# A change to a kernel

A Trainium2 kernel in raw Bass. Each change is traced through the code before it is run; then its result is given, and at the end why.

## The inputs

From the reference program:

~~~python
kernel_name = 'mk_early_fusion_d2_tok_img768_r4_0912c6'
~~~

The reference program's inputs, by name, type and shape:

~~~text
x: float32 [32, 3, 64, 64]
txt: float32 [32, 77, 192]
L0_tok_W: float32 [192, 768]
L0_tok_b: float32 [192]
L0_attn_qkv_weight: float32 [576, 192]
L0_attn_qkv_bias: float32 [576]
L0_attn_proj_weight: float32 [192, 192]
L0_attn_proj_bias: float32 [192]
L0_ffn_gate_w: float32 [8, 192]
L0_ffn_shared_gate: float32 [2, 768, 192]
L0_ffn_shared_up: float32 [2, 768, 192]
L0_ffn_shared_down: float32 [2, 192, 768]
L0_ffn_routed_gate: float32 [8, 768, 192]
L0_ffn_routed_up: float32 [8, 768, 192]
L0_ffn_routed_down: float32 [8, 192, 768]
L1_attn_W_in: float32 [192, 1548]
L1_attn_conv_w: float32 [4, 1548]
L1_attn_theta_raw: float32 [1, 1, 12, 64, 1]
L1_attn_w_int_raw: float32 [1, 1, 6, 2, 64, 1]
L1_attn_decay_slopes: float32 [12]
L1_attn_score_scale: float32 [12]
L1_attn_score_bias: float32 [12]
L1_attn_phase_scale: float32 [12]
L1_attn_gated_norm_weight: float32 [1536]
L1_attn_W_readout: float32 [12, 128, 384]
L1_attn_W_gate: float32 [192, 1536]
L1_attn_W_out: float32 [2304, 192]
L1_ffn_ln1_g: float32 [192]
L1_ffn_ln1_b: float32 [192]
L1_ffn_qkv_w: float32 [576, 192]
L1_ffn_proj_w: float32 [192, 192]
L1_ffn_proj_b: float32 [192]
L1_ffn_ln2_g: float32 [192]
L1_ffn_ln2_b: float32 [192]
L1_ffn_gate_w: float32 [8, 192]
L1_ffn_gate_b: float32 [8]
L1_ffn_w1: float32 [8, 768, 192]
L1_ffn_b1: float32 [8, 768]
L1_ffn_w2: float32 [8, 192, 768]
L1_ffn_b2: float32 [8, 192]
~~~

## The kernel

This version passes the check below. Parts that the changes do not touch are left out, as marked.

~~~python
from contextlib import ExitStack, contextmanager
import numpy as np
import concourse.bass as bass
from concourse import mybir
F32 = mybir.dt.float32
BF16 = mybir.dt.bfloat16
I32 = mybir.dt.int32
ALU = mybir.AluOpType
ACT = mybir.ActivationFunctionType
X = mybir.AxisListType.X
ds = bass.ds
B, NP_, NTXT, D = 32, 16, 77, 192
L = NP_ + NTXT
T = B * L
TP = 124
TPG = 3
SPG = 4
GT = TP * TPG
G = T // GT
NTILE = T // TP
D1 = D - 128
KP = 768
HEADS, HD = 12, 16
HID, NE = 768, 8
IC = HID // 128
assert GT == SPG * L and G * GT == T
class Core:
# ... lines 28 to 30 left out
        self.H = self.sb(ctx, "H", [TP, NTILE * D])
        self.x0 = self.sb(ctx, "x0", [128, T])
        self.x1 = self.sb(ctx, "x1", [D1, T])
        self.ident = self.sb(ctx, "ident", [128, 128])
        self.ones_row = self.sb(ctx, "ones_row", [1, 128])
        self.eps5 = self.sb(ctx, "eps5", [128, 1])
        self.eps6 = self.sb(ctx, "eps6", [128, 1])
        self.PS = ctx.enter_context(nc.psum_tensor("PS", [128, 8, 512], F32))
    def sb(self, ctx, name, shape, dt=F32):
        return ctx.enter_context(self.nc.sbuf_tensor(name, shape, dt))
    def sem(self, ctx, name):
        self.sems.append(self.nc.alloc_semaphore(name))
        return self.sems[-1]
    @contextmanager
    def phase(self):
        self.sems = []
        with ExitStack() as ctx:
            yield ctx
        for sem in self.sems:
            self.nc.gpsimd.sem_clear(sem)
        self.nc.extend_free_semaphores([sem.num for sem in self.cleared])
        self.cleared = self.sems
def embed(k, a):
# ... lines 54 to 56 left out
    with k.phase() as ctx:
# ... lines 58 to 67 left out
        with nc.Block() as block:
            @block.sync
            def _(sp):
# ... lines 71 to 75 left out
                for m in range(NPT):
                    sp.wait_ge(ev, m + 1)
                    sp.dma_start(a["h0"][8 * m:8 * m + 8, 0:NP_, :], eo[:, m, :]).then_inc(joined, 16)
                sp.wait_ge(joined, 16 * (NPT + 1))
                sp.dma_start(k.H[:, :].rearrange("p (t d) -> p t d", d=D),
                             a["h0"].rearrange("b l d -> (b l) d").rearrange("(t p) d -> p t d", p=TP)).then_inc(h_in, 16)
                sp.wait_ge(h_in, 16)
            @block.vector
            def _(v):
                v.memset(k.ones_row[:, :], 1.0).then_inc(consts, 1)
                v.memset(k.eps5[:, :], 1e-5).then_inc(consts, 1)
                v.memset(k.eps6[:, :], 1e-6).then_inc(consts, 1)
            @block.tensor
            def _(pe):
                pe.wait_ge(loaded, 64)
                pe.wait_ge(consts, 3)
                for m in range(NPT):
                    for c in range(KC):
                        pe.matmul(k.PS[:, m, 0:D], xp[:, c, m * 128:(m + 1) * 128], wp[:, c, :],
                                  start=(c == 0), stop=False)
                    pe.matmul(k.PS[:, m, 0:D], k.ones_row[:, :], bp[:, :], start=False, stop=True).then_inc(mm, 1)
            @block.scalar
            def _(act):
                for m in range(NPT):
                    act.wait_ge(mm, m + 1)
                    act.activation(eo[:, m, :], k.PS[:, m, 0:D], ACT.Copy).then_inc(ev, 1)
def layernorm(k, tag, src, keep=None, gain=None):
    nc = k.nc
    with k.phase() as ctx:
# ... lines 105 to 118 left out
        with nc.Block() as block:
            if gain:
                @block.sync
                def _(sp):
                    for n, ap in enumerate(gain):
                        sp.dma_start(gb[0:128, n:n + 1], ap[0:128, :]).then_inc(gb_in, 16)
                        sp.dma_start(gb[0:D1, n + 2:n + 3], ap[128:D, :]).then_inc(gb_in, 16)
            @block.vector
            def _(v):
                with v.Fori(0, NTILE) as t:
                    v.bn_stats(st[:, ds(t * 6, 6)], src[:, ds(t * D, D)]).then_inc(stats, 1)
                v.wait_ge(stats, NTILE)
# ... lines 131 to 133 left out
                v.reciprocal(rs[:, :], sd[:, :]).then_inc(rs_ready, 1)
# ... lines 135 to 149 left out
            def _(pe):
                if keep is not None:
                    return
                pe.sem_inc(turned, 2)
# ... lines 154 to 164 left out
            def _(act):
                act.wait_ge(aggr, NTILE)
                act.activation(sd[:, :], mv[:, :].rearrange("p (t s) -> p t s", s=2)[:, :, 1], ACT.Sqrt,
                               bias=k.eps5[0:TP, :]).then_inc(sd_ready, 1)
                if keep is not None:
                    return
                act.sem_inc(ps_free, 2)
                if gain:
                    act.wait_ge(gb_in, 64)
                with act.Fori(0, G // 2) as i:
                    for half in range(2):
                        g = i * 2 + half
                        act.wait_ge(turned, g + 3)
                        for c, (dst, n) in enumerate(((k.x0, 128), (k.x1, D1))):
                            if gain:
                                ins = act.activation(dst[:, ds(g * GT, GT)], k.PS[0:n, 2 * half + c, 0:GT], ACT.Identity,
                                                     scale=gb[0:n, 2 * c:2 * c + 1], bias=gb[0:n, 2 * c + 1:2 * c + 2])
# ... lines 182 to 184 left out
def attention(k, tag, resid, w, proj, proj_b, qk_b=None, v_b=None, smooth=False):
    nc = k.nc
    NC = HEADS // 4
    WQK = 2 * NC * 128
    WC = WQK + D
    VA = HD + 1
    with k.phase() as ctx:
        w0 = k.sb(ctx, tag + "w0", [128, WC])
        w1 = k.sb(ctx, tag + "w1", [D1, WC])
        p0 = k.sb(ctx, tag + "p0", [128, D])
        p1 = k.sb(ctx, tag + "p1", [D1, D])
        pb = k.sb(ctx, tag + "pb", [1, D])
        qkb = k.sb(ctx, tag + "qkb", [128, 2 * NC])
        vb = k.sb(ctx, tag + "vb", [1, D])
        xg0 = k.sb(ctx, tag + "xg0", [128, GT])
        xg1 = k.sb(ctx, tag + "xg1", [D1, GT])
        qT = k.sb(ctx, tag + "qT", [128, NC, GT])
        kbd = k.sb(ctx, tag + "kbd", [128, NC, SPG, 4, L])
        vo = k.sb(ctx, tag + "vo", [L, 2, HEADS, VA])
        P = k.sb(ctx, tag + "P", [L, 2, NC, 4, L])
        PT = k.sb(ctx, tag + "PT", [L, 2, NC, 4, L])
        mx = k.sb(ctx, tag + "mx", [L, 2, NC, 4])
        rz = k.sb(ctx, tag + "rz", [L, 2, HEADS])
        o = k.sb(ctx, tag + "o", [L, 2, HEADS, HD])
        oT0 = k.sb(ctx, tag + "oT0", [128, GT])
# ... lines 210 to 221 stand in the diff
                         (p1[:, :], proj[128:D, :]), (pb[:, :], proj_b)]
                if qk_b is not None:
                    loads += [(qkb[:, :], qk_b), (vb[:, :], v_b)]
                for dst, src in loads:
                    sp.dma_start(dst, src).then_inc(s["w_in"], 16)
            n_loads = 7 if qk_b is not None else 5
            def ready(e):
                e.wait_ge(s["w_in"], 16 * n_loads)
                e.wait_ge(s["prep"], 3)
                if smooth:
                    e.wait_ge(s["smoothed"], 4)
            @block.gpsimd
            def _(po):
                po.memset(kbd[:, :, :, :, :], 0.0).then_inc(s["prep"], 1)
                for half in range(2):
# ... lines 237 to 250 stand in the diff
                        v.tensor_reduce(sm[0:n, c:c + 1], xx[:, :], X, ALU.max, apply_absolute_value=True).then_inc(s["smooth_max"], 1)
                        v.tensor_reduce(sm[0:n, 2 + c:3 + c], ww[:, :], X, ALU.max, apply_absolute_value=True).then_inc(s["smooth_max"], 1)
                    v.wait_ge(s["smooth_ln"], 4)
                    for c, n in enumerate((128, D1)):
                        v.tensor_scalar(sm[0:n, 6 + c:7 + c], sm[0:n, 6 + c:7 + c], -0.65, None, ALU.mult).then_inc(s["smooth_sum"], 1)
                    v.wait_ge(s["smooth_sum"], 2)
                    for c, n in enumerate((128, D1)):
                        v.scalar_tensor_tensor(sm[0:n, 8 + c:9 + c], sm[0:n, 4 + c:5 + c], 0.35, sm[0:n, 6 + c:7 + c],
                                               ALU.mult, ALU.add).then_inc(s["smooth_sum"], 1)
                    v.wait_ge(s["smooth_exp"], 2)
                    for c, n in enumerate((128, D1)):
                        v.tensor_scalar(sm[0:n, 10 + c:11 + c], sm[0:n, 10 + c:11 + c], 4.0 / 3.0, None, ALU.mult).then_inc(s["smooth_cs"], 1)
                    v.wait_ge(s["smooth_cs"], 2)
                    for c, n in enumerate((128, D1)):
                        v.tensor_scalar(sm[0:n, 12 + c:13 + c].bitcast(I32), sm[0:n, 10 + c:11 + c].bitcast(I32),
                                        -8388608, None, ALU.bitwise_and).then_inc(s["smooth_cs"], 1)
                    v.wait_ge(s["smooth_cs"], 4)
                    for c, n in enumerate((128, D1)):
                        v.reciprocal(sm[0:n, 14 + c:15 + c], sm[0:n, 12 + c:13 + c]).then_inc(s["smooth_inv"], 1)
                    v.wait_ge(s["smooth_inv"], 2)
                    for c, (xx, ww, n) in enumerate(((k.x0, w0, 128), (k.x1, w1, D1))):
# ... lines 272 to 278 stand in the diff
                            r = slice(32 * j, 32 * j + 32)
                            dst = kbd[r, c, :, j, :]
                            src = k.PS[r, TB + c, 0:GT].rearrange("p (s l) -> p s l", s=SPG)
                            if qk_b is not None:
                                ins = v.tensor_scalar(dst, src, qkb[r, NC + c:NC + c + 1], None, ALU.add)
# ... lines 284 to 322 stand in the diff
                    act.wait_ge(s["smooth_max"], 4)
                    for c, n in enumerate((128, D1)):
                        for q in (0, 2):
                            act.activation(sm[0:n, 4 + q + c:5 + q + c], sm[0:n, q + c:q + c + 1], ACT.Ln).then_inc(s["smooth_ln"], 1)
                    act.wait_ge(s["smooth_sum"], 4)
# ... lines 328 to 334 stand in the diff
                            ins = act.activation(qT[:, c, :], k.PS[:, SB + c, 0:GT], ACT.Identity, bias=qkb[:, c:c + 1])
                        else:
                            ins = act.activation(qT[:, c, :], k.PS[:, SB + c, 0:GT], ACT.Copy)
                        ins.then_inc(s["q_ev"], 1)
                    for c in range(NC):
                        act.wait_ge(s["qk_mm"], g * 2 * NC + NC + c + 1)
                        for j in (0, 1):
                            r = slice(32 * j, 32 * j + 32)
                            dst = kbd[r, c, :, j, :]
                            src = k.PS[r, TB + c, 0:GT].rearrange("p (s l) -> p s l", s=SPG)
                            if qk_b is not None:
                                ins = act.activation(dst, src, ACT.Identity, bias=qkb[r, NC + c:NC + c + 1])
# ... lines 347 to 439 stand in the diff
    with k.phase() as ctx:
        g0 = k.sb(ctx, tag + "g0", [128, 128])
        g1 = k.sb(ctx, tag + "g1", [D1, 128])
        gbias = k.sb(ctx, tag + "gbias", [128, 1])
        b2s = k.sb(ctx, tag + "b2s", [NE, D])
        lt = k.sb(ctx, tag + "lt", [128, GT])
        big = lambda n: k.sb(ctx, tag + n, [TP, NTILE, NE])
        lg, pr, key, cand, oh1, oh2, rank = (big(n) for n in ("lg", "pr", "key", "cand", "oh1", "oh2", "rank"))
        r1 = k.sb(ctx, tag + "r1", [TP, 8, NTILE])
        cwg = k.sb(ctx, tag + "cwg", [TP, TPG, NE])
        cwT = k.sb(ctx, tag + "cwT", [NE, GT])
        w_in = k.sem(ctx, tag + "w_in")
        lt_mm = k.sem(ctx, tag + "lt_mm")
        lt_ready = k.sem(ctx, tag + "lt_ready")
# ... lines 454 to 463 left out
        n_loads = 2 + (gate_b is not None) + (b2 is not None)
        with nc.Block() as block:
            @block.sync
            def _(sp):
                sp.dma_start(g0[:, :], gate[0:128, :]).then_inc(w_in, 16)
                sp.dma_start(g1[:, :], gate[128:D, :]).then_inc(w_in, 16)
                if gate_b is not None:
                    sp.dma_start(gbias[:, :], gate_b).then_inc(w_in, 16)
                if b2 is not None:
                    sp.dma_start(b2s[:, :], b2).then_inc(w_in, 16)
            @block.tensor
            def _(pe):
# ... lines 476 to 499 left out
            def _(act):
                act.wait_ge(w_in, 16 * n_loads)
                with act.Fori(0, G) as g:
# ... lines 503 to 506 left out
                    else:
                        act.activation(lt[:, :], k.PS[:, 0, 0:GT], ACT.Copy).then_inc(lt_ready, 1)
                    act.wait_ge(l_turned, g + 2)
                    act.activation(lg[:, ds(g * TPG, TPG), :], k.PS[0:TP, 1, 0:TPG * 128].rearrange("p (t e) -> p t e", e=128)[:, :, 0:NE], ACT.Copy).then_inc(l_ready, 1)
                act.wait_ge(shifted, 1)
                act.activation(pr[:, :, :], pr[:, :, :], ACT.Exp).then_inc(exp_ready, 1)
                if b2 is None:
                    return
                with act.Fori(0, G) as g:
                    act.wait_ge(cw_turned, g + 2)
                    act.wait_ge(b_mm, g + 1)
                    act.activation(cwT[:, :], k.PS[0:NE, 2, 0:GT], ACT.Copy).then_inc(cwT_ready, 1)
            @block.vector
            def _(v):
                for sem in (lt_ready, l_ready, l_turned, cw_turned, cwT_ready, b_added, b_mm):
                    v.sem_inc(sem, 1)
# ... lines 523 to 525 left out
                def after(ins):
                    nonlocal done
                    done += 1
                    ins.then_inc(step, 1)
                    v.wait_ge(step, done)
# ... lines 531 to 538 left out
                v.tensor_tensor(pr[:, :, :], lg[:, :, :], over(r1[:, 0, :]), ALU.subtract).then_inc(shifted, 1)
# ... lines 540 to 563 left out
                with v.Fori(0, G) as g:
                    v.wait_ge(cw_turned, g + 1)
                    v.tensor_copy(cwg[:, :, :], cwv[:, ds(g * TPG, TPG), 0:NE]).then_inc(cwg_ready, 1)
# ... lines 567 to 571 left out
def experts(k, tag, cw, n_exp, up, down, gated, b1=None):
# ... lines 573 to 579 left out
    with k.phase() as ctx:
# ... lines 581 to 606 left out
        y_added = k.sem(ctx, tag + "y_added")
        N_LOADS = 4
        with nc.Block() as block:
            @block.sync
            def _(sp):
                if b1 is not None:
                    sp.dma_start(b1s[:, :], b1).then_inc(b1_in, 16)
                with sp.Fori(0, n_exp) as e:
                    sp.wait_ge(w_split, e + 1)
                    sp.dma_start(f0[:, :], up[ds(e, 1), 0:128, :].rearrange("a p n -> (a p) n")).then_inc(w_in, 16)
                    sp.dma_start(f1[0:D1, :], up[ds(e, 1), 128:D, :].rearrange("a p n -> (a p) n")).then_inc(w_in, 16)
                    sp.dma_start(f1[D1:2 * D1, :], up[ds(e, 1), 128:D, :].rearrange("a p n -> (a p) n")).then_inc(w_in, 16)
                    sp.dma_start(fd[:, :].rearrange("p (c n) -> p c n", n=D),
                                 down[ds(e, 1), :, :].rearrange("a (c p) n -> p (a c) n", p=128)).then_inc(w_in, 16)
            @block.gpsimd
            def _(po):
# ... lines 623 to 636 left out
            def _(pe):
                pe.sem_inc(down_mm, NB)
                def first(h, n, c, g):
# ... lines 640 to 662 left out
                def group(h, g, ng, before):
                    for c in range(IC):
                        first(h, ng * IC + c, c, g)
                        if c >= LAG:
                            second(h, ng * IC + (c - LAG), c - LAG, ng)
                        elif before is not None:
                            second(before, (ng - 1) * IC + (c + IC - LAG), c + IC - LAG, ng - 1)
# ... lines 670 to 690 left out
            def _(act):
# ... lines 692 to 714 left out
            def _(v):
# ... lines 716 to 731 left out
                def add(e, g, ng):
                    v.wait_ge(down_mm, ng * IC + IC + NB)
                    for j in range(TPG):
                        t = g * TPG + j
                        r = k.H[:, ds(t * D, D)]
                        v.scalar_tensor_tensor(r, k.PS[0:TP, 4 + j, 0:D], cw[:, ds(t * n_exp + e, 1)], r,
                                               ALU.mult, ALU.add).then_inc(y_added, 1)
                def group(ng, before):
                    for c in range(IC):
                        if gated:
                            chunk(ng * IC + c, c)
                        if c == LAG - 1 and before is not None:
                            add(*before)
                        low(ng * IC + c, c)
# ... lines 746 to 763 left out
def memory_mixer(k, tag, a):
    nc = k.nc
    NWO = 3 * NKC
    with k.phase() as ctx:
# ... lines 768 to 802 left out
        BC, SS, RO, OB = 2, 3, 4, 6
        out_tile = lambda j: k.PS[0:TP, OB + j // 2, (j % 2) * D:(j % 2 + 1) * D]
        def after(e, sem, value):
            if not isinstance(value, int) or value > 0:
                e.wait_ge(s[sem], value)
        with nc.Block() as block:
            @block.sync
            def _(sp):
                for dst, src in ((wi0[:, :], a["mm_wi"][0:128, :]), (wi1[:, :], a["mm_wi"][128:D, :]),
                                 (cwt[:, :, :], a["mm_cw"]),
                                 (par[:, 0:3, :], a["mm_par"]), (hp[:, 0:3], a["mm_hp"]),
                                 (sel[:, :, :], a["c_sel"]), (tw[:, :], a["c_dist"]), (mask[:, :], a["c_mask"]),
                                 (mean[:, :], a["c_mean"]),
                                 (wg0[:, :], a["mm_wg"][0:128, :]), (wg1[:, :], a["mm_wg"][128:D, :])):
                    sp.dma_start(dst, src).then_inc(s["w_in"], 16)
                for dst, src in ((nw[:, :], a["mm_nw"]), (wr[:, :, :], a["mm_wr"]), (wo[:, :, :], a["mm_wo"])):
                    sp.dma_start(dst, src).then_inc(s["w_late"], 16)
            @block.tensor
            def _(pe):
# ... lines 822 to 839 left out
                def gate(g, c, i):
# ... lines 841 to 846 left out
                    hd = heads_of(c)[i]
# ... lines 848 to 856 left out
                def readout(g, c, i, q):
# ... lines 858 to 865 left out
                    hd = heads_of(c)[i]
# ... lines 867 to 940 left out
            def _(act):
# ... lines 942 to 1101 left out
            def _(v):
# ... lines 1103 to 1149 left out
                def phase(g, c):
                    i = g * NKC + c
                    v.wait_ge(s["abs_ready"], i + 1)
                    v.wait_ge(s["r_ready"], i + 1)
                    v.scalar_tensor_tensor(ab[:, :], ab[:, :], 1.0, r[:, c, :], ALU.add, ALU.mult).then_inc(s["newton"], 1)
                    v.wait_ge(s["newton"], i * 2 + 1)
                    v.scalar_tensor_tensor(ab[:, :], ab[:, :], 2.0, r[:, c, :], ALU.subtract, ALU.mult).then_inc(s["newton"], 1)
                    v.wait_ge(s["newton"], i * 2 + 2)
                    v.scalar_tensor_tensor(cs[:, c % 2, 1, :], z[:, 1 + c, :], par[:, 3, c:c + 1], ab[:, :], ALU.mult, ALU.mult).then_inc(s["phi_ready"], 1)
# ... lines 1159 to 1176 left out
                def values(g, c, i):
# ... lines 1178 to 1180 left out
                    v.scalar_tensor_tensor(y0[:, i, :], t0[:, i, :], 1.0, k.PS[:, RO + (3 * i) % 2, 0:GT], ALU.add, ALU.mult).then_inc(s["y_ready"], 1)
                def rest(g, c, i):
# ... lines 1183 to 1186 left out
                    v.scalar_tensor_tensor(y1[vr, c % 2, :], t1[vr, :], 1.0, k.PS[vr, RO + (3 * i + 2) % 2, 0:GT], ALU.add, ALU.mult).then_inc(s["y_ready"], 1)
                def add(g):
                    v.wait_ge(s["wo_mm"], (g + 1) * NWO + WO0)
                    for j in range(TPG):
                        h = k.H[:, ds((g * TPG + j) * D, D)]
                        ins = v.tensor_tensor(h, out_tile(j), h, ALU.add)
                    ins.then_inc(s["o_added"], 1)
                def norm(g):
                    v.wait_ge(s["rs_a"], g * 2 + 2)
                    v.scalar_tensor_tensor(rn[:, :], k.PS[:, SS, 0:GT], 1e-6, rq[:, :], ALU.add, ALU.mult).then_inc(s["rs_v"], 1)
                    v.wait_ge(s["rs_v"], g * 2 + 1)
                    v.tensor_tensor(rn[:, :], rn[:, :], rq[:, :], ALU.mult).then_inc(s["rs_v"], 1)
                    v.wait_ge(s["rs_v"], g * 2 + 2)
                    after(v, "hn_ready", g * KH)
                    v.scalar_tensor_tensor(rs[:, :], rn[:, :], 3.0, rq[:, :], ALU.subtract, ALU.mult).then_inc(s["rs_ready"], 1)
# ... lines 1202 to 1251 left out
            def _(po):
                po.wait_ge(s["w_late"], 16 * N_LATE)
                for hd in range(KH):
                    po.tensor_scalar(wr[:, hd, :], wr[:, hd, :], nw[:, hd:hd + 1], -0.5, ALU.mult, ALU.mult).then_inc(s["wr_scaled"], 1)
                po.tensor_scalar(wo[:, :, :], wo[:, :, :], 0.5, None, ALU.mult).then_inc(s["wo_scaled"], 1)
                def rotate(g, c):
# ... lines 1258 to 1260 left out
                    po.wait_ge(s["kvw_ready"], i + 1)
                    po.wait_ge(s["trig_ready"], i + 1)
                    po.tensor_tensor(ri[:, p, :, :], cs[:, p, :, :], kvw[:, p, :].unsqueeze(1).to_broadcast([128, 2, GT]), ALU.mult).then_inc(s["rot_ready"], 1)
                def products(g, c):
                    p = c % 2
                    i = g * NKC + c
                    po.wait_ge(s["run_ready"], i + 1)
                    after(po, "f_ready", i - 1)
                    if c % 2 == 0:
                        po.wait_ge(s["q_ready"], g * (2 * NQC) + (c + 2))
# ... lines 1271 to 1274 left out
                def gated(g, c):
                    po.wait_ge(s["f_ready"], g * NKC + c + 1)
                    po.wait_ge(s["g_ready"], g * KH + 2 * c + 2)
                    for i, hd in enumerate(heads_of(c)):
                        ins = po.tensor_tensor(f[:, hd, :], f[:, hd, :], sg[:, c % 2, i, :], ALU.mult)
                    ins.then_inc(s["h_ready"], 1)
                def normalise(g, c):
                    po.wait_ge(s["rs_ready"], g + 1)
                    for hd in heads_of(c):
                        po.tensor_tensor(f[:, hd, :], f[:, hd, :], rs[:, :], ALU.mult).then_inc(s["hn_ready"], 1)
                def round_of(B, C):
                    for t in range(NKC + 2):
                        if C is not None and t == 0:
                            normalise(C, 0)
                        if B is not None and t < NKC:
                            rotate(B, t)
                        if C is not None and t + 1 < NKC:
                            normalise(C, t + 1)
                        if B is not None and 1 <= t <= NKC:
                            products(B, t - 1)
                        if B is not None and t >= 2:
                            gated(B, t - 2)
                round_of(0, None)
                with po.Fori(1, G - 1) as g:
# ... lines 1299 to 1344 stand in the diff
        def _(v):
            v.tensor_tensor(k.H[:, :], k.H[:, :], k.Zr[:, :], ALU.add)
def store(k, out):
    nc = k.nc
    with k.phase() as ctx:
        stored = k.sem(ctx, "stored")
        with nc.Block() as block:
            @block.sync
            def _(sp):
                sp.dma_start(out.rearrange("b l d -> (b l) d").rearrange("(t p) d -> p t d", p=TP),
                             k.H[:, :].rearrange("p (t d) -> p t d", d=D)).then_inc(stored, 16)
                sp.wait_ge(stored, 16)
def layout(x):
    def col(v, n=1):
        return v.reshape(-1, n)
    def heads32(w):
        p = np.zeros((HEADS, 32) + w.shape[1:], w.dtype)
        p[:, 0:HD] = w.reshape((HEADS, HD) + w.shape[1:])
        return p.reshape((HEADS * 32,) + w.shape[1:])
# ... lines 1364 to 1388 left out
    def chunks(w):
        sc = np.zeros(w.shape[:-1] + (1, 128), w.dtype)
# ... lines 1391 to 1442 left out
~~~

## The check

Each version is built for the chip and then run in the instruction-level simulator with its race detector on. The run must end, and the outputs must be finite and agree with the reference within bounds. A version can fail by a data race, a semaphore race, a deadlock, NaN or inf, wrong values, a read of memory that it has not written, or a refusal by the build. The simulator fills memory that was never written with NaN and refuses most reads of bytes that still belong to an earlier tile.

## Change 1, to the kernel above

~~~diff
--- before.py
+++ after.py
@@ -210,12 +210,21 @@
         oT1 = k.sb(ctx, tag + "oT1", [D1, GT])
         sm = k.sb(ctx, tag + "sm", [128, 16])
         names = ("w_in", "smooth_max", "smooth_ln", "smooth_sum", "smooth_exp", "smooth_cs", "smooth_inv", "smoothed",
-                 "prep", "xg_ready", "qk_mm", "q_ev", "k_ev_a", "k_ev_v", "v_mm", "v_ev", "s_mm", "mx_ready",
+                 "prep", "xg_begun", "xg_ready", "qk_mm", "q_ev", "k_ev_a", "k_ev_v", "v_mm", "v_ev", "s_mm", "mx_ready",
                  "s_free", "p_ready", "p_turned", "pt_ready", "o_mm", "rz_ready", "o_ready", "o_turned", "ot_ready",
                  "y_mm", "y_added")
         s = {n: k.sem(ctx, tag + n) for n in names}
         with nc.Block() as block:
             SB, TB, VB, OB = 0, NC, 2 * NC, 2 * NC + 1
+            OT = 4 * L
+            def after(e, sem, value):
+                if not isinstance(value, int) or value > 0:
+                    e.wait_ge(s[sem], value)
+            def all_groups(e, group):
+                group(0, True, False)
+                with e.Fori(1, G - 1) as g:
+                    group(g, False, False)
+                group(G - 1, False, True)
             @block.sync
             def _(sp):
                 loads = [(w0[:, :], w[0:128, :]), (w1[:, :], w[128:D, :]), (p0[:, :], proj[0:128, :]),
@@ -237,14 +246,15 @@
                     po.memset(vo[:, half, :, HD:VA], 1.0).then_inc(s["prep"], 1)
                 if smooth:
                     po.wait_ge(s["smoothed"], 4)
-                with po.Fori(0, G) as g:
-                    po.wait_ge(s["v_mm"], g * SPG + 1)
+                def group(g, first, last):
+                    if not first:
+                        po.wait_ge(s["v_mm"], g * SPG)
+                        po.sem_inc(s["xg_begun"], 1)
                     po.tensor_copy(xg0[:, :], k.x0[:, ds(g * GT, GT)]).then_inc(s["xg_ready"], 1)
                     po.tensor_copy(xg1[:, :], k.x1[:, ds(g * GT, GT)]).then_inc(s["xg_ready"], 1)
+                all_groups(po, group)
             @block.vector
             def _(v):
-                for n in ("v_mm", "o_mm", "y_added", "v_ev", "s_free", "pt_ready", "ot_ready"):
-                    v.sem_inc(s[n], 1)
                 if smooth:
                     v.wait_ge(s["w_in"], 16 * n_loads)
                     for c, (xx, ww, n) in enumerate(((k.x0, w0, 128), (k.x1, w1, D1))):
@@ -272,7 +282,7 @@
                         v.tensor_scalar(ww[:, :], ww[:, :], sm[0:n, 12 + c:13 + c], None, ALU.mult).then_inc(s["smoothed"], 1)
                         v.tensor_scalar(xx[:, :], xx[:, :], sm[0:n, 14 + c:15 + c], None, ALU.mult).then_inc(s["smoothed"], 1)
                 ready(v)
-                with v.Fori(0, G) as g:
+                def k_blocks(g):
                     for c in range(NC):
                         v.wait_ge(s["qk_mm"], g * 2 * NC + NC + c + 1)
                         for j in (2, 3):
@@ -284,39 +294,55 @@
                             else:
                                 ins = v.tensor_copy(dst, src)
                         ins.then_inc(s["k_ev_v"], 1)
-                    def softmax_shift(n):
-                        u = g * SPG + n
-                        h = n % 2
-                        v.wait_ge(s["v_mm"], u + 2)
-                        v.wait_ge(s["o_mm"], u + 1)
-                        v.tensor_copy(vo[:, h, :, 0:HD], k.PS[0:L, VB, 0:D].rearrange("p (h d) -> p h d", d=HD)).then_inc(s["v_ev"], 1)
-                        v.wait_ge(s["s_mm"], u + 1)
-                        sc = k.PS[0:L, SB:SB + NC, 0:4 * L].rearrange("p c (j l) -> p c j l", j=4)
-                        v.tensor_reduce(mx[:, h, :, :], sc, X, ALU.max).then_inc(s["mx_ready"], 1)
-                        v.wait_ge(s["mx_ready"], u + 1)
-                        for c in range(NC):
-                            ins = v.tensor_tensor(P[:, h, c, :, :], sc[:, c, :, :],
-                                                  mx[:, h, c, :].unsqueeze(2).to_broadcast([L, 4, L]), ALU.subtract)
-                        ins.then_inc(s["s_free"], 1)
-                    def normalise(n):
-                        u = g * SPG + n
-                        h = n % 2
-                        v.wait_ge(s["o_mm"], u + 2)
-                        oo = k.PS[0:L, OB, 0:HEADS * VA].rearrange("p (h d) -> p h d", d=VA)
-                        v.reciprocal(rz[:, h, :], oo[:, :, HD]).then_inc(s["rz_ready"], 1)
-                        v.wait_ge(s["rz_ready"], u + 1)
-                        v.tensor_tensor(o[:, h, :, :], oo[:, :, 0:HD], rz[:, h, :].unsqueeze(2).to_broadcast([L, HEADS, HD]),
-                                        ALU.mult).then_inc(s["o_ready"], 1)
-                    for n in range(SPG + 1):
-                        if n < SPG:
-                            softmax_shift(n)
-                        if n > 0:
-                            normalise(n - 1)
+                def softmax_shift(u, h):
+                    v.wait_ge(s["s_mm"], u + 1)
+                    sc = k.PS[0:L, SB:SB + NC, 0:4 * L].rearrange("p c (j l) -> p c j l", j=4)
+                    v.tensor_reduce(mx[:, h, :, :], sc, X, ALU.max).then_inc(s["mx_ready"], 1)
+                    v.wait_ge(s["mx_ready"], u + 1)
+                    after(v, "p_turned", u - 1)
+                    for c in range(NC):
+                        ins = v.tensor_tensor(P[:, h, c, :, :], sc[:, c, :, :],
+                                              mx[:, h, c, :].unsqueeze(2).to_broadcast([L, 4, L]), ALU.subtract)
+                    ins.then_inc(s["s_free"], 1)
+                    v.wait_ge(s["v_mm"], u + 1)
+                    after(v, "o_mm", u - 1)
+                    v.tensor_copy(vo[:, h, :, 0:HD], k.PS[0:L, VB, 0:D].rearrange("p (h d) -> p h d", d=HD)).then_inc(s["v_ev"], 1)
+                def normalise(u, h):
+                    v.wait_ge(s["o_mm"], u + 1)
+                    oo = k.PS[0:L, OB, 0:HEADS * VA].rearrange("p (h d) -> p h d", d=VA)
+                    v.reciprocal(rz[:, h, :], oo[:, :, HD]).then_inc(s["rz_ready"], 1)
+                    v.wait_ge(s["rz_ready"], u + 1)
+                    after(v, "o_turned", u - 1)
+                    v.tensor_tensor(o[:, h, :, :], oo[:, :, 0:HD], rz[:, h, :].unsqueeze(2).to_broadcast([L, HEADS, HD]),
+                                    ALU.mult).then_inc(s["o_ready"], 1)
+                def add(g):
                     v.wait_ge(s["y_mm"], g + 1)
                     for j in range(TPG):
                         r = resid[:, ds((g * TPG + j) * D, D)]
-                        ins = v.tensor_tensor(r, k.PS[0:TP, SB + j, 0:D], r, ALU.add)
+                        ins = v.tensor_tensor(r, k.PS[0:TP, TB + j, 0:D], r, ALU.add)
                     ins.then_inc(s["y_added"], 1)
+                def group(g, first, last):
+                    u = g * SPG
+                    if first:
+                        k_blocks(0)
+                        softmax_shift(0, 0)
+                    softmax_shift(u + 1, 1)
+                    if not first:
+                        normalise(u - 1, 1)
+                    softmax_shift(u + 2, 0)
+                    normalise(u, 0)
+                    softmax_shift(u + 3, 1)
+                    if not first:
+                        add(g - 1)
+                    normalise(u + 1, 1)
+                    if not last:
+                        k_blocks(g + 1)
+                    normalise(u + 2, 0)
+                    if not last:
+                        softmax_shift(u + 4, 0)
+                all_groups(v, group)
+                normalise(G * SPG - 1, 1)
+                add(G - 1)
             @block.scalar
             def _(act):
                 if smooth:
@@ -328,7 +354,7 @@
                     for c, n in enumerate((128, D1)):
                         act.activation(sm[0:n, 10 + c:11 + c], sm[0:n, 8 + c:9 + c], ACT.Exp).then_inc(s["smooth_exp"], 1)
                 ready(act)
-                with act.Fori(0, G) as g:
+                def q_and_k(g):
                     for c in range(NC):
                         act.wait_ge(s["qk_mm"], g * 2 * NC + c + 1)
                         if qk_b is not None:
@@ -347,93 +373,125 @@
                             else:
                                 ins = act.activation(dst, src, ACT.Copy)
                         ins.then_inc(s["k_ev_a"], 1)
-                    def exps(n):
-                        u = g * SPG + n
-                        h = n % 2
-                        act.wait_ge(s["s_free"], u + 2)
-                        act.activation(P[:, h, :, :, :], P[:, h, :, :, :], ACT.Exp, scale=float(HD) ** -0.5).then_inc(s["p_ready"], 1)
-                        act.wait_ge(s["p_turned"], u + 1)
-                        for c in range(NC):
-                            ins = act.activation(PT[:, h, c, :, :], k.PS[0:L, TB + c, 0:4 * L].rearrange("p (j l) -> p j l", j=4), ACT.Copy)
-                        ins.then_inc(s["pt_ready"], 1)
-                    def turn_out(n):
-                        u = g * SPG + n
-                        act.wait_ge(s["o_turned"], u + 1)
-                        act.activation(oT0[:, n * L:(n + 1) * L], k.PS[:, OB, 210:210 + L], ACT.Copy).then_inc(s["ot_ready"], 1)
-                        act.activation(oT1[:, n * L:(n + 1) * L], k.PS[0:D1, OB, 310:310 + L], ACT.Copy).then_inc(s["ot_ready"], 1)
-                    for n in range(SPG + 1):
-                        if n < SPG:
-                            exps(n)
-                        if n > 0:
-                            turn_out(n - 1)
+                def exps(u, h):
+                    act.wait_ge(s["s_free"], u + 1)
+                    act.activation(P[:, h, :, :, :], P[:, h, :, :, :], ACT.Exp, scale=float(HD) ** -0.5).then_inc(s["p_ready"], 1)
+                def turned_p(u, h):
+                    act.wait_ge(s["p_turned"], u + 1)
+                    after(act, "o_mm", u - 1)
+                    for c in range(NC):
+                        ins = act.activation(PT[:, h, c, :, :], k.PS[0:L, TB + c, 0:4 * L].rearrange("p (j l) -> p j l", j=4), ACT.Copy)
+                    ins.then_inc(s["pt_ready"], 1)
+                def turned_out(u, n):
+                    act.wait_ge(s["o_turned"], u + 1)
+                    act.activation(oT0[:, n * L:(n + 1) * L], k.PS[:, TB, OT:OT + L], ACT.Copy).then_inc(s["ot_ready"], 1)
+                    act.activation(oT1[:, n * L:(n + 1) * L], k.PS[0:D1, TB + 1, OT:OT + L], ACT.Copy).then_inc(s["ot_ready"], 1)
+                def group(g, first, last):
+                    u = g * SPG
+                    if first:
+                        q_and_k(0)
+                        exps(0, 0)
+                    for n in range(SPG):
+                        if n + 1 == SPG and not last:
+                            q_and_k(g + 1)
+                        if n + 1 < SPG or not last:
+                            exps(u + n + 1, (n + 1) % 2)
+                        turned_p(u + n, n % 2)
+                        if n >= 2:
+                            turned_out(u + n - 2, n - 2)
+                        elif not first:
+                            turned_out(u + n - 2, n + 2)
+                all_groups(act, group)
+                for n in (2, 3):
+                    turned_out((G - 1) * SPG + n, n)
             @block.tensor
             def _(pe):
                 ready(pe)
-                with pe.Fori(0, G) as g:
-                    pe.wait_ge(s["y_added"], g + 1)
+                def q_and_k(g):
                     for half, base in ((0, SB), (1, TB)):
                         for c in range(NC):
                             wc = slice((half * NC + c) * 128, (half * NC + c + 1) * 128)
                             pe.matmul(k.PS[:, base + c, 0:GT], w0[:, wc], k.x0[:, ds(g * GT, GT)], start=True, stop=False)
                             pe.matmul(k.PS[:, base + c, 0:GT], w1[:, wc], k.x1[:, ds(g * GT, GT)], start=False, stop=True).then_inc(s["qk_mm"], 1)
-                    pe.wait_ge(s["xg_ready"], g * 2 + 2)
-                    def v_and_scores(n):
-                        u = g * SPG + n
-                        pe.wait_ge(s["v_ev"], u + 1)
-                        t = slice(n * L, (n + 1) * L)
-                        pe.matmul(k.PS[0:L, VB, 0:D], xg0[:, t], w0[:, WQK:WC], start=True, stop=False)
-                        ins = pe.matmul(k.PS[0:L, VB, 0:D], xg1[:, t], w1[:, WQK:WC], start=False, stop=v_b is None)
-                        if v_b is not None:
-                            ins = pe.matmul(k.PS[0:L, VB, 0:D], k.ones_row[:, 0:L], vb[:, :], start=False, stop=True)
-                        ins.then_inc(s["v_mm"], 1)
-                        if n == 0:
-                            pe.wait_ge(s["q_ev"], g * NC + NC)
-                            pe.wait_ge(s["k_ev_a"], g * NC + NC)
-                            pe.wait_ge(s["k_ev_v"], g * NC + NC)
-                        pe.wait_ge(s["s_free"], u + 1)
-                        for c in range(NC):
-                            ins = pe.matmul(k.PS[0:L, SB + c, 0:4 * L], qT[:, c, t], kbd[:, c, n, :, :], start=True, stop=True)
-                        ins.then_inc(s["s_mm"], 1)
-                    def turn_p(n):
-                        u = g * SPG + n
-                        h = n % 2
-                        pe.wait_ge(s["p_ready"], u + 1)
-                        pe.wait_ge(s["pt_ready"], u + 1)
-                        for c in range(NC):
-                            for j in range(4):
-                                ins = pe.transpose(k.PS[0:L, TB + c, j * L:(j + 1) * L], P[:, h, c, j, :], k.ident[0:L, 0:L])
-                        ins.then_inc(s["p_turned"], 1)
-                    def weigh(n):
-                        u = g * SPG + n
-                        h = n % 2
-                        pe.wait_ge(s["v_ev"], u + 2)
-                        pe.wait_ge(s["pt_ready"], u + 2)
-                        pe.wait_ge(s["ot_ready"], 2 * u + 1)
-                        for hd in range(HEADS):
-                            ins = pe.matmul(k.PS[0:L, OB, hd * VA:(hd + 1) * VA], PT[:, h, hd // 4, hd % 4, :], vo[:, h, hd, :],
-                                            start=True, stop=True)
-                        ins.then_inc(s["o_mm"], 1)
-                    def turn_o(n):
-                        u = g * SPG + n
-                        h = n % 2
-                        pe.wait_ge(s["o_ready"], u + 1)
-                        oc = o[:, h, :, :].rearrange("p h d -> p (h d)")
-                        pe.transpose(k.PS[:, OB, 210:210 + L], oc[:, 0:128], k.ident[0:L, 0:L])
-                        pe.transpose(k.PS[0:D1, OB, 310:310 + L], oc[:, 128:D], k.ident[0:L, 0:L]).then_inc(s["o_turned"], 1)
-                    v_and_scores(0)
-                    for n in range(SPG):
-                        turn_p(n)
-                        if n + 1 < SPG:
-                            v_and_scores(n + 1)
-                        weigh(n)
-                        turn_o(n)
-                    pe.wait_ge(s["ot_ready"], g * 2 * SPG + 2 * SPG + 1)
+                def scores_and_v(g, n):
+                    u = g * SPG + n
+                    t = slice(n * L, (n + 1) * L)
+                    if n == 0:
+                        pe.wait_ge(s["q_ev"], g * NC + NC)
+                        pe.wait_ge(s["k_ev_a"], g * NC + NC)
+                        pe.wait_ge(s["k_ev_v"], g * NC + NC)
+                        pe.wait_ge(s["xg_ready"], g * 2 + 2)
+                    after(pe, "s_free", u)
+                    for c in range(NC):
+                        ins = pe.matmul(k.PS[0:L, SB + c, 0:4 * L], qT[:, c, t], kbd[:, c, n, :, :], start=True, stop=True)
+                    ins.then_inc(s["s_mm"], 1)
+                    after(pe, "v_ev", u)
+                    pe.matmul(k.PS[0:L, VB, 0:D], xg0[:, t], w0[:, WQK:WC], start=True, stop=False)
+                    ins = pe.matmul(k.PS[0:L, VB, 0:D], xg1[:, t], w1[:, WQK:WC], start=False, stop=v_b is None)
+                    if v_b is not None:
+                        ins = pe.matmul(k.PS[0:L, VB, 0:D], k.ones_row[:, 0:L], vb[:, :], start=False, stop=True)
+                    ins.then_inc(s["v_mm"], 1)
+                def turn(p, o_too, h):
+                    after(pe, "pt_ready", p)
+                    after(pe, "ot_ready", 2 * (p - 2))
+                    if o_too:
+                        turn_o(p - 2, h)
+                    pe.wait_ge(s["p_ready"], p + 1)
+                    for c in range(NC):
+                        for j in range(4):
+                            ins = pe.transpose(k.PS[0:L, TB + c, j * L:(j + 1) * L], P[:, h, c, j, :], k.ident[0:L, 0:L])
+                    ins.then_inc(s["p_turned"], 1)
+                def weigh(u, h):
+                    pe.wait_ge(s["v_ev"], u + 1)
+                    pe.wait_ge(s["pt_ready"], u + 1)
+                    after(pe, "o_ready", u)
+                    for hd in range(HEADS):
+                        ins = pe.matmul(k.PS[0:L, OB, hd * VA:(hd + 1) * VA], PT[:, h, hd // 4, hd % 4, :], vo[:, h, hd, :],
+                                        start=True, stop=True)
+                    ins.then_inc(s["o_mm"], 1)
+                def turn_o(u, h):
+                    pe.wait_ge(s["o_ready"], u + 1)
+                    oc = o[:, h, :, :].rearrange("p h d -> p (h d)")
+                    pe.transpose(k.PS[:, TB, OT:OT + L], oc[:, 0:128], k.ident[0:L, 0:L])
+                    pe.transpose(k.PS[0:D1, TB + 1, OT:OT + L], oc[:, 128:D], k.ident[0:L, 0:L]).then_inc(s["o_turned"], 1)
+                def project(g):
+                    pe.wait_ge(s["ot_ready"], g * 2 * SPG + 2 * SPG)
                     for j in range(TPG):
                         t = slice(j * TP, (j + 1) * TP)
-                        pe.matmul(k.PS[0:TP, SB + j, 0:D], oT0[:, t], p0[:, :], start=True, stop=False)
-                        pe.matmul(k.PS[0:TP, SB + j, 0:D], oT1[:, t], p1[:, :], start=False, stop=False)
-                        ins = pe.matmul(k.PS[0:TP, SB + j, 0:D], k.ones_row[:, 0:TP], pb[:, :], start=False, stop=True)
+                        pe.matmul(k.PS[0:TP, TB + j, 0:D], oT0[:, t], p0[:, :], start=True, stop=False)
+                        pe.matmul(k.PS[0:TP, TB + j, 0:D], oT1[:, t], p1[:, :], start=False, stop=False)
+                        ins = pe.matmul(k.PS[0:TP, TB + j, 0:D], k.ones_row[:, 0:TP], pb[:, :], start=False, stop=True)
                     ins.then_inc(s["y_mm"], 1)
+                def group(g, first, last):
+                    u = g * SPG
+                    if first:
+                        q_and_k(0)
+                        scores_and_v(0, 0)
+                    for n in range(SPG):
+                        if n + 1 < SPG:
+                            scores_and_v(g, n + 1)
+                        elif not last:
+                            pe.wait_ge(s["s_free"], u + SPG)
+                            pe.wait_ge(s["pt_ready"], u + SPG - 1)
+                            pe.wait_ge(s["ot_ready"], 2 * (u + 1))
+                            q_and_k(g + 1)
+                        if n >= 1 or not first:
+                            weigh(u + n - 1, (n - 1) % 2)
+                        if n + 1 == SPG and not last:
+                            scores_and_v(g + 1, 0)
+                        if n == 2 and not first:
+                            project(g - 1)
+                            pe.wait_ge(s["y_added"], g)
+                        turn(u + n, n >= 2 or not first, n % 2)
+                all_groups(pe, group)
+                u = G * SPG
+                weigh(u - 1, 1)
+                pe.wait_ge(s["pt_ready"], u)
+                pe.wait_ge(s["ot_ready"], 2 * (u - 2))
+                turn_o(u - 2, 0)
+                pe.wait_ge(s["ot_ready"], 2 * (u - 1))
+                turn_o(u - 1, 1)
+                project(G - 1)
 def router(k, tag, cw, gate, on_softmax, gate_b=None, b2=None, n_cols=NE):
     nc = k.nc
     NTE = NTILE * NE
@@ -1299,46 +1357,30 @@
                     round_of(g, g - 1)
                 round_of(G - 1, G - 2)
                 round_of(None, G - 1)
-START = 0
-STOP = 9
 def program(nc, a, out):
     with ExitStack() as ctx:
         k = Core(nc, ctx)
         embed(k, a)
-        if START: debug_start(k, a)
-        if START < 1:
-            layernorm(k, "ln1_", k.H)
-            attention(k, "at1_", k.H, a["at1_w"], a["at1_proj"], a["at1_proj_b"], a["at1_qk_b"], a["at1_v_b"], smooth=True)
-        if START < 2 and STOP >= 2:
-            with ExitStack() as part:
-                layernorm(k, "ln2_", k.H)
-                cw = k.sb(part, "cw1", [TP, NTILE * (NE + 2)])
-                router(k, "rt1_", cw, a["rt1_gate"], True, n_cols=NE + 2)
-                experts(k, "ex1_", cw, NE + 2, a["ex1_up"], a["ex1_down"], True)
-        if START < 3 and STOP >= 3:
-            layernorm(k, "ln3_", k.H)
-            memory_mixer(k, "mm_", a)
-        if START < 4 and STOP >= 4:
-            with ExitStack() as part:
-                k.Zr = k.sb(part, "Zr", [TP, NTILE * D])
-                layernorm(k, "ln4_", k.H, keep=k.Zr)
-                layernorm(k, "ln5_", k.Zr, gain=(a["ln1_g"], a["ln1_b"]))
-                attention(k, "at2_", k.Zr, a["at2_w"], a["at2_proj"], a["at2_proj_b"])
-                layernorm(k, "ln6_", k.Zr, gain=(a["ln2_g"], a["ln2_b"]))
-                add_branch(k)
-                cw = k.sb(part, "cw2", [TP, NTILE * NE])
-                router(k, "rt2_", cw, a["rt2_gate"], False, gate_b=a["rt2_gate_b"], b2=a["ex2_b2"])
-                experts(k, "ex2_", cw, NE, a["ex2_up"], a["ex2_down"], False, b1=a["ex2_b1"])
+        layernorm(k, "ln1_", k.H)
+        attention(k, "at1_", k.H, a["at1_w"], a["at1_proj"], a["at1_proj_b"], a["at1_qk_b"], a["at1_v_b"], smooth=True)
+        with ExitStack() as part:
+            layernorm(k, "ln2_", k.H)
+            cw = k.sb(part, "cw1", [TP, NTILE * (NE + 2)])
+            router(k, "rt1_", cw, a["rt1_gate"], True, n_cols=NE + 2)
+            experts(k, "ex1_", cw, NE + 2, a["ex1_up"], a["ex1_down"], True)
+        layernorm(k, "ln3_", k.H)
+        memory_mixer(k, "mm_", a)
+        with ExitStack() as part:
+            k.Zr = k.sb(part, "Zr", [TP, NTILE * D])
+            layernorm(k, "ln4_", k.H, keep=k.Zr)
+            layernorm(k, "ln5_", k.Zr, gain=(a["ln1_g"], a["ln1_b"]))
+            attention(k, "at2_", k.Zr, a["at2_w"], a["at2_proj"], a["at2_proj_b"])
+            layernorm(k, "ln6_", k.Zr, gain=(a["ln2_g"], a["ln2_b"]))
+            add_branch(k)
+            cw = k.sb(part, "cw2", [TP, NTILE * NE])
+            router(k, "rt2_", cw, a["rt2_gate"], False, gate_b=a["rt2_gate_b"], b2=a["ex2_b2"])
+            experts(k, "ex2_", cw, NE, a["ex2_up"], a["ex2_down"], False, b1=a["ex2_b1"])
         store(k, out)
-def debug_start(k, a):
-    nc = k.nc
-    with k.phase() as ctx:
-        q = k.sem(ctx, "dbg")
-        with nc.Block() as block:
-            @block.sync
-            def _(sp):
-                sp.dma_start(k.H[:, :].rearrange("p (t d) -> p t d", d=D), a["start"].rearrange("b l d -> (b l) d").rearrange("(t p) d -> p t d", p=TP)).then_inc(q, 16)
-                sp.wait_ge(q, 16)
 def add_branch(k):
     with k.nc.Block() as block:
         @block.vector
~~~

### Trace

1. The diff, hunk by hunk.
 - Names: adds semaphore `xg_begun`; adds `OT = 4 * L`, the guarded wait `after`, and `all_groups` (first group peeled, `Fori(1, G - 1)`, last group peeled).
 - Pool: before the `xg0`/`xg1` copies it waits on `v_mm` without an offset and increments `xg_begun`, except in the first group.
 - Vector: seven starting `sem_inc` calls removed; `softmax_shift`, `normalise`, `add` reordered across groups; projection is read from banks `TB + j`.
 - Scalar: `q_and_k(g + 1)` is hoisted into trip n = 3; the turned output is read from `TB`, `TB + 1` at column `OT`.
 - Tensor: scores before V, weighing one unit late, turning the output two units late, projecting a group late into `TB`, plus a tail.
 - `program`: `START`, `STOP` and `debug_start` removed.

2. Numbers. L = 93, GT = 372, G = 8, 32 units, NC = 3. Banks are SB 0..2, TB 3..5, VB 6, OB 7. `OT` is 372 and `OT + L` is 465, inside 512 columns. P turns and K use columns 0..371 and the projection 0..191, so the output turn at 372..464 overlaps none of them. `weigh` uses 12 * 17 = 204 columns of bank 7. No SBUF tensor is added.

3. Offsets after the starting increments went. PE's old `v_ev >= u + 1` included one free increment; `after(pe, "v_ev", u)` now asks for u real ones. `s_free` u, `pt_ready` p, `s_free` u + 1 on Scalar and `o_mm` u + 1 in `normalise` count the same way. `ot_ready` rises by 2 per unit: `2 * (p - 2)` means units 0..p-3 are evacuated, right before `turn_o(p - 2)`. With integers at or below zero `after` emits nothing; in the loop g >= 1, so the smallest value, `2 * (p - 2)` at p = 4, is 4.

4. Start of the pipeline. PE: q/k(0), scores 0, scores 1, turn 0, scores 2, weigh 0, turn 1, scores 3, weigh 1, turn 2 with output 0. Vector: K blocks, shifts 0, 1, 2, normalise 0, shift 3, normalise 1. Does shift 2 block? It needs `p_turned` 1 and `o_mm` 1, from turn 0 and weigh 0; weigh 0 needs `v_ev` 1 and `pt_ready` 1, both from earlier work. Scores 2 needs `s_free` 2 and `v_ev` 2, from shift 1. Weigh 1 needs `o_ready` 1 from normalise 0, which follows shift 2. Shift 3 then needs `o_mm` 2, weigh 1. No cycle.

5. Group boundary, u = 0. PE at n = 3 waits `s_free` 4, `pt_ready` 3, `ot_ready` 2, then overwrites banks 0..5. Is a reader left? Shift 3 has left SB, `turned_p(2)` has left TB, and output 0, turned inside turn 2, has been copied. `qT` and `kbd` are rewritten only after `qk_mm` of the next group, which follows `s_free` 4 and hence all four score matmuls. The order closes both WARs.

6. Does that boundary deadlock? Scalar at n = 3 runs `q_and_k(1)`, `exps(4)`, then `turned_p(3)`. PE issues q/k(1), weigh 2 (`pt_ready` 3 from n = 2, `o_ready` 2 from normalise 1), scores 4, turn 3. Scores 4 needs `k_ev_v` 6, from `k_blocks(1)` after normalise 1, whose `o_mm` 2 exists. `exps(4)` needs shift 4, which needs `s_mm` 5, `p_turned` 3 and `o_mm` 3: turn 2 and weigh 2, all earlier in PE order. Turn 3 needs `p_ready` 4, given at Scalar n = 2. Every wait points backward.

7. Middle group g = 1, u = 4. Trip 0: scores 5, weigh 3, turn 4 with output 2. Trip 1: scores 6, weigh 4, turn 5 with output 3. Trip 2: scores 7, weigh 5, `project(0)`, wait `y_added` 1, turn 6. `project(0)` waits `ot_ready` 8, units 0..3; Scalar reaches `turned_out(3)` after `turned_p(5)`, with `o_turned` 4 from turn 5. Vector reaches `add(0)` after shift 7, which needs `s_mm` 8 and `o_mm` 6, both issued before `project(0)`. The add therefore finishes and PE proceeds.

8. Can `project(0)` overwrite turned P of unit 5 in TB? `weigh(5)` immediately before it waits `pt_ready` 6, so that evacuation is complete. Can turn 6 overwrite the projection? `pe.wait_ge(s["y_added"], g)` stands between them. Does Scalar overwrite `oT0` column block 0 early? `turned_out(4, 0)` waits `o_turned` 5 from turn 6, after `y_added` 1 and hence `y_mm`. All three close.

9. PSUM collision inside TB. The Trainium skill's PSUM page says two engines on one bank and quadrant collide even at different columns, so disjoint columns prove nothing. `turn_o` signals `o_turned` while PE then writes P into the same banks. Could Scalar read at `OT` meanwhile? Scalar runs `turned_p(u + n)` first, waiting for that turn's `p_turned`, which its last transpose raises. The next PE write waits both `pt_ready` p and `ot_ready` 2(p - 2). Vector's `add` reads TB when Scalar has finished `turned_out(u - 1)` and cannot pass `p_turned` of the turn held behind `y_added`. K evacuation gives Scalar partitions 0..63 and Vector 64..127, different quadrants.

10. Double buffers. P[h] waits `p_turned` u - 1, so unit u - 2 is turned; PT[h] and vo[h] wait `o_mm` u - 1; o[h] waits `o_turned` u - 1. Each covers the earlier user of that half. OB is rewritten after `o_ready` u, and VB after `v_ev` u. `rz_ready` and `mx_ready` keep the same-engine RAW waits that the VectorE page requires.

11. Pool. For g = 1 it waits `v_mm` 4, all V matmuls of group 0, then rewrites xg; PE reads after `xg_ready` 4. Is `v_mm` 4 reachable? Scores 3 with V is at trip 2, before scores 4. `xg_begun` has no waiter in the attention code; only Pool raises it and the phase clears it on Pool, so no ambiguous wait arises.

12. Accumulation groups. V, q/k and projection groups each finish in their bank before another start there; scores, weighing and turns are single. A `start=True` clearing bits in TB harms no open sum.

13. Tail. After turn 31, `weigh(31)` needs `o_ready` 31 from normalise 30. PE waits `pt_ready` 32 and `ot_ready` 60; Scalar's last trip ended with `turned_out(29)`, giving exactly 60. `turn_o(30)`, wait 62, `turn_o(31)`, then `project(7)` waits 64. Normalise 31 needs `o_turned` 30, from turn 31. `add(7)` waits `y_mm` 8. Counts match and all units are written.

14. `program` calls the same phases as `START = 0`, `STOP = 9` did. Other users of the removed names would be in omitted lines; none is printed.

15. Weighing. No missing order, cycle or wrong count appears. The riskiest new access is the output turn sharing TB with P, closed by `turned_p` preceding `turned_out` on Scalar and by the paired waits in `turn`; the next is the late projection, closed by `weigh`'s `pt_ready` and by `y_added`. The forecast is a pass, with some residual risk in how the race detector judges same-engine reuse.

Verdict before the run: it passes the check (chance of passing: 86 in 100).

### Result

The version passed the check.

## Why change 1 passed

A near version failed with a data race:

~~~text
PsumBankConflict: PSUM bank conflict (core 0): Activation READ(PS) and the earlier PE WRITE(PS) both use PSUM bank 3, partitions 0-31, and nothing orders them: the earlier instruction is PE instruction #173 and engine Activation is only synchronized with PE instructions through #172.
Prior Instruction I-1096 :  PE Matmult wait:S[at1_o_ready]>=1 out=[dt.float32@PS_set+1908:[[4096, 128], [1, 93]]] in=[dt.float32@ident_set:[[128, 93], [1, 93]], dt.float32@at1_o_set:[[384, 93], [1, 128]]] start_tensor_calc=True stop_tensor_calc=True is_transpose=True tile_size=(128, 128) tile_position=(0, 0) 
[cut]
~~~

From that version to this one (the hunks that bear on the fault; one other is left out):

~~~diff
--- before.py
+++ after.py
@@ -432,8 +432,10 @@
                         ins = pe.matmul(k.PS[0:L, VB, 0:D], k.ones_row[:, 0:L], vb[:, :], start=False, stop=True)
                     ins.then_inc(s["v_mm"], 1)
-                def turn_p(u, h):
-                    pe.wait_ge(s["p_ready"], u + 1)
-                    after(pe, "pt_ready", u)
-                    after(pe, "ot_ready", 2 * (u - 2))
+                def turn(p, o_too, h):
+                    after(pe, "pt_ready", p)
+                    after(pe, "ot_ready", 2 * (p - 2))
+                    if o_too:
+                        turn_o(p - 2, h)
+                    pe.wait_ge(s["p_ready"], p + 1)
                     for c in range(NC):
                         for j in range(4):
@@ -481,7 +483,5 @@
                             project(g - 1)
                             pe.wait_ge(s["y_added"], g)
-                        turn_p(u + n, n % 2)
-                        if n >= 2 or not first:
-                            turn_o(u + n - 2, n % 2)
+                        turn(u + n, n >= 2 or not first, n % 2)
                 all_groups(pe, group)
                 u = G * SPG
~~~

The fragile place is the output turn, now written to `k.PS[:, TB, OT:OT + L]`, in the same banks as the turned P. The PSUM skill page makes collisions a matter of bank and quadrant, not columns, so the free columns 372 to 464 protect nothing. The rule that decides is that Scalar's waits up to the read must cover every PE write to the bank and quadrant it reads, except those that PE itself holds back until the read is done.

The near version ran `turn_p`, whose last transpose raises `p_turned`, and then `turn_o`. Scalar could pass `p_turned` and copy P from bank 3 while the output turn was still writing there. The message fits: I-1096 waits `at1_o_ready` >= 1 and writes at `PS_set+1908`, which is 3 * 512 + 372. Scalar was synchronized through PE #172, while the write is #173. As cut, the message prints in full only the PE instruction; that Scalar's read is the `PT` copy of `turned_p(2)` is likely.

Now `turn` calls `turn_o(p - 2, h)` before the P transposes. The TensorE page says matmuls complete in program order, so the one `p_turned` covers both writes, and Scalar runs `turned_p` before `turned_out`. The next turn waits `pt_ready` and `ot_ready`. `q_and_k(g + 1)` has its own three waits, and `project` follows `weigh`'s `pt_ready` and its own `ot_ready`. In the kernel before the change the output turn sat in bank `OB`, apart from P.

The trace in hindsight. Step 9 decided it: it asked about shared banks at different columns and closed it with `turned_p` running before `turned_out`, plus the paired waits. The near run shows that danger was real. It also shows that the reasons as step 15 sums them up are not enough: the near `turn_p` held the same paired waits, and the printed hunks leave Scalar's order alone. What closes it is the clause in step 9 that the turn's last transpose raises `p_turned`, in a turn that now begins with `turn_o`.

Step 3 is false in "the smallest value, `2 * (p - 2)` at p = 4, is 4". In the loop at g = 1, `normalise(u - 1, 1)` is unit 3 and waits `o_turned` for 2, so the smallest is 2. Nothing hung on it.

Step 14 leaned on omitted lines for other users of the removed names; the pass settles that for the build. The pass also settles the doubt about the race detector's view of same-engine reuse in this simulator; no chip run is shown.

To carry over. When two results of one engine are moved into a shared PSUM bank, check that the reader's waits up to the read cover every write to that bank and quadrant, except those that the writer itself holds back until the read is done, and not only the write to the columns being read.
